# A change to a kernel

A Trainium2 kernel in Tile. Each change is traced through the code before it is run; then its result is given, and at the end why.

## The inputs

From the reference program:

~~~python
kernel_name = 'mk_xattn_seq_d2_seqx_r2_eb1a96'
~~~

The reference program's inputs, by name, type and shape:

~~~text
x: float32 [4, 1024, 1024]
ctx_2048: float32 [4, 64, 1024]
mask_Bx1xSxS2_ff0: float32 [4, 1, 1024, 64]
mask_BxS2_bf1: bool [4, 64]
L0_xattn_Wq: float32 [1024, 1024]
L0_xattn_bq: float32 [1024]
L0_xattn_Wk: float32 [1024, 256]
L0_xattn_bk: float32 [256]
L0_xattn_Wv: float32 [1024, 256]
L0_xattn_bv: float32 [256]
L0_xattn_Wo: float32 [1024, 1024]
L0_xattn_bo: float32 [1024]
L0_xattn_gamma: float32 [1024]
L0_xattn_beta: float32 [1024]
L1_xattn_Wq: float32 [1024, 1024]
L1_xattn_Wk: float32 [1024, 1024]
L1_xattn_Wv: float32 [1024, 1024]
L1_xattn_Wo: float32 [1024, 1024]
L1_xattn_ln_gamma: float32 [1024]
L1_xattn_ln_beta: float32 [1024]
L1_xattn_gate: float32 [1]
~~~

## The kernel

This version passes the check below.

~~~python
from contextlib import ExitStack
import concourse.bass as bass
import concourse.tile as tile
from concourse import mybir
from concourse.masks import make_identity
from concourse._compat import with_exitstack
F32 = mybir.dt.float32
U8 = mybir.dt.uint8
AF = mybir.ActivationFunctionType
ALU = mybir.AluOpType
AX = mybir.AxisListType
P = 128
H = 1024
KC = H // P
HK = KC // 2
HW = H // 2
B = 4
L = 1024
S = 64
NTOK = B * L
SUB = 8
TB = SUB * P
HT = TB // 2
NSUB = NTOK // P
NBLK = NTOK // TB
NPAIR = NSUB // 2
Q = 32
NQ = P // Q
QW = H // NQ
PPB = NPAIR // B
HEADS0 = 32
BY_HEAD = 16
SCALE0 = 1.0 / 32.0**0.5
SCALE1 = 64.0**-0.5
EPS0 = 1e-6
EPS1 = 1e-5
MASKED = -3.0e38
LEAST_MAX = -1.0e38
@with_exitstack
def tile_two_cross_attentions(
    ctx: ExitStack,
    tc: tile.TileContext,
    x: bass.AP,
    cx: bass.AP,
    mask0: bass.AP,
    mask1: bass.AP,
    wq0: bass.AP,
    bq0: bass.AP,
    wk0: bass.AP,
    bk0: bass.AP,
    wv0: bass.AP,
    bv0: bass.AP,
    wo0: bass.AP,
    bo0: bass.AP,
    gamma0: bass.AP,
    beta0: bass.AP,
    wq1: bass.AP,
    wk1: bass.AP,
    wv1: bass.AP,
    wo1: bass.AP,
    gamma1: bass.AP,
    beta1: bass.AP,
    gate: bass.AP,
    y: bass.AP,
):
    nc = tc.nc
    def sub_ap(t):
        return slice(t * P, (t + 1) * P)
    const = ctx.enter_context(tc.tile_pool(name="const", bufs=1))
    dram = ctx.enter_context(tc.tile_pool(name="dram", bufs=1, space=bass.MemoryType.DRAM))
    wpool = ctx.enter_context(tc.tile_pool(name="weights", bufs=7))
    small = ctx.enter_context(tc.tile_pool(name="small", bufs=4))
    ps_wx = ctx.enter_context(tc.tile_pool(name="ps_wx", bufs=4, space=bass.MemoryType.PSUM))
    ps_one = ctx.enter_context(tc.tile_pool(name="ps_one", bufs=2, space=bass.MemoryType.PSUM))
    ps_big = ctx.enter_context(tc.tile_pool(name="ps_big", bufs=1, space=bass.MemoryType.PSUM))
    def big():
        return ps_big.tile([P, 1024], F32, tag="big", name="big")
    def one():
        return ps_one.tile([P, 512], F32, tag="one", name="one")
    def wx():
        return ps_wx.tile([P, 512], F32, tag="wx", name="wx")
    x1 = [dram.tile([2 * P, H], F32, tag=f"x1_{t}", name=f"x1_{t}") for t in range(NPAIR)]
    p0 = [dram.tile([P, 2048], F32, tag=f"p0_{t}", name=f"p0_{t}") for t in range(NSUB)]
    p1 = [dram.tile([2 * P, H], F32, tag=f"p1_{t}", name=f"p1_{t}") for t in range(NPAIR)]
    oTd = [dram.tile([P, KC, 2 * P], F32, tag=f"oT_{t}", name=f"oTd_{t}") for t in range(NPAIR)]
    qTd = [dram.tile([P, KC, TB], F32, tag=f"qT_{t}", name=f"qTd_{t}") for t in range(NBLK)]
    v0d = dram.tile([B * S, 256], F32, tag="v0d", name="v0d")
    kTd = dram.tile([P, KC, B * S], F32, tag="kTd", name="kTd")
    vTd = dram.tile([P, KC, B * S], F32, tag="vTd", name="vTd")
    ad = dram.tile([B, H, H], F32, tag="ad", name="ad")
    bd = dram.tile([B, H, H], F32, tag="bd", name="bd")
    def open_pool(stack, name, bufs, side="left"):
        return stack.enter_context(tc.tile_pool(name=name, bufs=bufs, side=side, reuse_waits="tile"))
    def new_block(tag, name):
        return wpool.tile([P, HK, HW], F32, tag=tag, name=name)
    def block_of(w, i, j, tag, name, turned=False):
        t = new_block(tag, name)
        cols = slice(j * HW, (j + 1) * HW)
        if turned:
            rows = w.rearrange("(a k j) o -> a j k o", a=NQ, j=Q)
            for a in range(NQ):
                nc.sync.dma_start(
                    out=t[a * Q : (a + 1) * Q], in_=rows[a, :, i * HK : (i + 1) * HK, cols]
                )
        else:
            nc.sync.dma_start(
                out=t, in_=w[i * HW : (i + 1) * HW, cols].rearrange("(k p) o -> p k o", p=P)
            )
        return t
    def left_weight(w, tag, name):
        r = {"A11": block_of(w, 0, 0, tag, f"{name}_A11", True)}
        r["A12"] = block_of(w, 1, 0, tag, f"{name}_A12", True)
        r["S2"] = new_block(tag, f"{name}_S2")
        r["S3"] = block_of(w, 0, 1, tag, f"{name}_A21", True)
        r["S1"] = new_block(tag, f"{name}_S1")
        r["S4"] = new_block(tag, f"{name}_S4")
        r["A22"] = block_of(w, 1, 1, tag, f"{name}_A22", True)
        tt = nc.vector.tensor_tensor
        return r, [
            lambda: tt(r["S1"], r["S3"], r["A22"], ALU.add),
            lambda: tt(r["S3"], r["A11"], r["S3"], ALU.subtract),
            lambda: tt(r["S2"], r["S1"], r["A11"], ALU.subtract),
            lambda: tt(r["S4"], r["A12"], r["S2"], ALU.subtract),
        ]
    def right_sums(r):
        tt = nc.vector.tensor_tensor
        return [
            lambda: tt(r["T1"], r["T1"], r["B11"], ALU.subtract),
            lambda: tt(r["T2"], r["B22"], r["T1"], ALU.subtract),
            lambda: tt(r["T3"], r["T2"], r["B11"], ALU.subtract),
            lambda: tt(r["N4"], r["B21"], r["T2"], ALU.subtract),
        ]
    def right_weight(w, tag, name, turned=False):
        r = {"B11": block_of(w, 0, 0, tag, f"{name}_B11", turned)}
        r["T1"] = block_of(w, 0, 1, tag, f"{name}_B12", turned)
        r["B22"] = block_of(w, 1, 1, tag, f"{name}_B22", turned)
        r["B21"] = block_of(w, 1, 0, tag, f"{name}_B21", turned)
        for n in ("T3", "T2", "N4"):
            r[n] = new_block(tag, f"{name}_{n}")
        return r, right_sums(r)
    def run(steps):
        for s in steps:
            s()
    attention = ExitStack()
    kv0pool = open_pool(attention, "kv0", 1, "right")
    early_cm = ExitStack()
    xpools = [open_pool(early_cm, "xrows_0", 4, "right")]
    kv1_cm = ExitStack()
    kv1pool = open_pool(kv1_cm, "kv1", 2, "right")
    scratch_cm = ExitStack()
    scratch = open_pool(scratch_cm, "scratch", 1)
    cnat = []
    for i in range(2):
        t = scratch.tile([P, H], F32, tag="cnat", name=f"ctx_{i}", bufs=2)
        nc.sync.dma_start(out=t, in_=cx[i * P : (i + 1) * P, :])
        cnat.append(t)
    wkv0 = []
    for w, n in ((wk0, "wk0"), (wv0, "wv0")):
        t = wpool.tile([P, KC, 256], F32, tag="wb", name=n)
        nc.sync.dma_start(out=t, in_=w.rearrange("(k p) o -> p k o", p=P))
        wkv0.append(t)
    def constant(ap, shape, name, dt=F32, pool=const):
        t = pool.tile(shape, dt, tag=name, name=name)
        nc.sync.dma_start(out=t, in_=ap)
        return t
    bk_sb = constant(bk0, [P, 2], "bk")
    bv_sb = constant(bv0.partition_broadcast(P), [P, 256], "bv", F32, scratch)
    bq_sb = constant(bq0, [P, KC], "bq")
    gamma1_sb = constant(gamma1, [P, KC], "gamma1")
    beta1_sb = constant(beta1, [P, KC], "beta1")
    mask1_sb = constant(mask1.partition_broadcast(P), [P, B, S], "mask1", U8)
    gate_sb = constant(gate.partition_broadcast(P), [P, 1], "gate")
    w1k = {(i, j): block_of(wk1, i, j, "wb", f"wk1_{i}{j}") for j in range(2) for i in range(2)}
    w1v = {(i, j): block_of(wv1, i, j, "wb", f"wv1_{i}{j}") for j in range(2) for i in range(2)}
    w_q, w_q_sums = left_weight(wq0, "wa", "wq0")
    def load_quarters(t, rows, queue=nc.sync):
        v = rows.rearrange("(u i) (a w) -> a i u w", i=Q, a=NQ)
        for a in range(NQ):
            queue.dma_start(out=t[a * Q : (a + 1) * Q], in_=v[a])
    order = [(blk, i) for blk in range(NBLK) for i in range(4)]
    ahead = []
    free = [4, 2]
    def more_rows():
        while order and free[order[0][0] > 1]:
            blk, i = order.pop(0)
            free[blk > 1] -= 1
            xq = xpools[blk > 1].tile([P, 2 * NQ, QW], F32, tag="x", name=f"xq{blk}_{i}")
            at = blk * TB + i * 2 * P
            load_quarters(xq, x[at : at + 2 * P, :])
            ahead.append(xq)
    def done_with_rows(blk):
        free[blk > 1] += 1
        if len(xpools) > 1 or order[0][0] < 2:
            more_rows()
    more_rows()
    ident = const.tile([P, P], F32, tag="ident", name="ident")
    make_identity(nc, ident)
    key_bias = const.tile([P, B, S], F32, tag="kbias", name="key_bias")
    nc.vector.tensor_copy(key_bias, mask1_sb)
    nc.vector.tensor_scalar(key_bias, key_bias, 1.0, -MASKED, ALU.subtract, ALU.mult)
    def normalize_steps(t, eps, name, late=False):
        st = small.tile([P, 2, 6], F32, tag="st", name=f"st_{name}")
        mv = small.tile([P, 2], F32, tag="mv", name=f"mv_{name}")
        rstd = small.tile([P, 1], F32, tag="rstd", name=f"rstd_{name}")
        def stats(i):
            r = nc.vector.bn_stats(st[:, i, :], t[:, i * 512 : (i + 1) * 512])
            if late:
                tc.keep_in_program_order(r)
        def deviation():
            nc.vector.bn_aggr(mv, st.rearrange("p a b -> p (a b)"))
            nc.vector.tensor_scalar(rstd, mv[:, 1:2], eps, None, ALU.add)
            nc.scalar.activation(rstd, rstd, AF.Sqrt)
        def scale():
            nc.vector.reciprocal(rstd, rstd)
            nc.vector.tensor_scalar(t, t, mv[:, 0:1], rstd, ALU.subtract, ALU.mult)
        return [lambda: stats(0), lambda: stats(1), deviation, scale]
    def transpose_ctx(layer):
        ct = scratch.tile([P, KC, B * S], F32, tag="ct", name=f"ctxT{layer}", bufs=2)
        for k in range(KC):
            ps = one() if k % 2 else wx()
            for i in range(2):
                nc.tensor.transpose(ps[:, i * P : (i + 1) * P], cnat[i][:, sub_ap(k)], ident)
            if layer == 0 and k % 2:
                nc.scalar.copy(ct[:, k, :], ps[:, 0:256])
            elif layer == 0:
                nc.vector.tensor_copy(ct[:, k, :], ps[:, 0:256])
            else:
                nc.vector.tensor_scalar(
                    ct[:, k, :], ps[:, 0:256], gamma1_sb[:, k : k + 1], beta1_sb[:, k : k + 1],
                    ALU.mult, ALU.add,
                )
        return ct
    kv0 = kv0pool.tile([P, 2048], F32, tag="kv0", name="kv0")
    nc.gpsimd.memset(kv0, 0.0)
    k0bd = kv0[:, 0:1024].rearrange("p (b c n) -> p b c n", b=B, c=2)
    v0bd = kv0[:, 1024:2048].rearrange("p (b c i n) -> p b c i n", b=B, c=2, i=2)
    ct = transpose_ctx(0)
    for c in range(2):
        ps = one()
        for k in range(KC):
            nc.tensor.matmul(
                ps[:, 0:256], wkv0[0][:, k, sub_ap(c)], ct[:, k, :], start=(k == 0), stop=(k == KC - 1)
            )
        for j in range(4):
            q = slice(j * 32, (j + 1) * 32)
            nc.vector.tensor_scalar(
                k0bd[q, :, c, (j % 2) * S : (j % 2 + 1) * S], ps[q, 0:256].rearrange("p (b s) -> p b s", b=B),
                bk_sb[q, c : c + 1], SCALE0, ALU.add, ALU.mult,
            )
    for i in range(2):
        run(normalize_steps(cnat[i], EPS1, f"ctx{i}", True))
    for bb in range(2):
        ps = one()
        for k in range(KC):
            nc.tensor.matmul(
                ps[:, 0:256], ct[:, k, sub_ap(bb)], wkv0[1][:, k, :],
                start=(k == 0), stop=(k == KC - 1),
            )
        v = scratch.tile([P, 256], F32, tag="v0", name=f"v0_{bb}", bufs=2)
        nc.vector.tensor_tensor(v, ps[:, 0:256], bv_sb, ALU.add)
        nc.sync.dma_start(out=v0d[sub_ap(bb), :], in_=v)
    for e in range(2):
        for i in range(2):
            j = 2 * i + e
            for c in range(2):
                at = c * P + j * 32
                nc.sync.dma_start(
                    out=v0bd[e * S : (e + 1) * S, :, c, i, e * 32 : (e + 1) * 32],
                    in_=v0d[:, at : at + 32].rearrange("(b s) d -> s b d", b=B),
                )
    ct = transpose_ctx(1)
    kv1 = []
    for w, dst, n in ((w1k, kTd, "k1"), (w1v, vTd, "v1")):
        kvT = kv1pool.tile([P, KC, B * S], F32, tag="k1", name=n)
        for c in range(KC):
            ps = one() if c % 2 else wx()
            for k in range(KC):
                nc.tensor.matmul(
                    ps[:, 0:256], w[k // HK, c // HK][:, k % HK, sub_ap(c % HK)], ct[:, k, :],
                    start=(k == 0), stop=(k == KC - 1),
                )
            nc.scalar.copy(kvT[:, c, :], ps[:, 0:256])
        kv1.append((dst, kvT))
    tanh_gate = const.tile([P, 1], F32, tag="tanh", name="tanh_gate")
    nc.scalar.activation(tanh_gate, gate_sb, AF.Tanh)
    run(w_q_sums)
    def two():
        b = big()
        return [b[:, 0:512], b[:, 512:1024]]
    def turn(nat, dst, banks=None):
        for h in range(2):
            ps = banks[h] if banks else one()
            for k in range(HK):
                nc.tensor.transpose(ps[:, sub_ap(k)], nat[:, sub_ap(h * HK + k)], ident)
            nc.scalar.copy(dst(h), ps.rearrange("p (k l) -> p k l", k=HK))
    def turn_quarters(t, dst, ks):
        k0, k1 = ks
        nc.vector.transpose(
            dst.rearrange("p k (u i) -> p k u i", i=Q),
            t[:, :, k0 * Q : k1 * Q].rearrange("p u (k j) -> p k u j", j=Q),
        )
    def left_out(o, pool, name):
        a11, a21 = o[:, 0:HK, 0:P], o[:, 0:HK, P : 2 * P]
        a12, a22 = o[:, HK:KC, 0:P], o[:, HK:KC, P : 2 * P]
        s = {n: pool.tile([P, HK, P], F32, tag=n, name=f"{n}_{name}") for n in ("S1", "S2", "S4")}
        nc.vector.tensor_tensor(s["S1"], a21, a22, ALU.add)
        nc.vector.tensor_tensor(s["S2"], s["S1"], a11, ALU.subtract)
        nc.vector.tensor_tensor(a21, a11, a21, ALU.subtract)
        nc.vector.tensor_tensor(s["S4"], a12, s["S2"], ALU.subtract)
        return {"A11": a11, "A12": a12, "A22": a22, "S3": a21, **s}
    def project(a, w, r, fill, bias=None, tail=None):
        fresh = set()
        def product(bank, s, m, first, last):
            for k in range(HK):
                nc.tensor.matmul(
                    bank, a[s][:, k, :], w[m][:, k, :],
                    start=first and k == 0, stop=last and k == HK - 1, skip_group_check=True,
                )
        def add(u, n, bank):
            at = r[u][:, n * 512 : (n + 1) * 512]
            if bias is None or (u, n) in fresh:
                nc.vector.tensor_tensor(at, bank, at, ALU.add)
            else:
                fresh.add((u, n))
                at = at.rearrange("p (h s) -> p h s", s=S)
                nc.vector.tensor_tensor(
                    at, bank.rearrange("p (h s) -> p h s", s=S),
                    bias.unsqueeze(1).to_broadcast([P, 512 // S, S]), ALU.add,
                )
        share = -(-len(fill) // 7)
        def others():
            for _ in range(min(share, len(fill))):
                fill.pop(0)()
        X, V = wx(), wx()
        product(X, "A11", "B11", True, False)
        add(0, 0, X)
        others()
        product(X, "S2", "T2", False, False)
        add(1, 0, X)
        others()
        product(V, "S3", "T3", True, False)
        add(1, 1, V)
        others()
        product(X, "S1", "T1", False, False)
        add(1, 1, X)
        others()
        product(X, "S4", "B22", False, True)
        add(0, 1, X)
        others()
        if tail:
            tail()
        product(V, "A22", "N4", False, True)
        add(1, 0, V)
        others()
        W = wx()
        product(W, "A12", "B21", True, True)
        add(0, 0, W)
        others()
    def softmax_front(s, floor, name, late=False):
        mx = small.tile([P, 16], F32, tag="mx", name=f"mx_{name}")
        def largest():
            r = nc.vector.tensor_reduce(mx, s, AX.X, ALU.max)
            if late:
                tc.keep_in_program_order(r)
            if floor:
                nc.vector.tensor_scalar(mx, mx, LEAST_MAX, None, ALU.max)
        def powers():
            nc.vector.tensor_tensor(s, s, mx.unsqueeze(2).to_broadcast([P, 16, S]), ALU.subtract)
            nc.scalar.activation(s, s, AF.Exp)
        return [largest, powers]
    def softmax_back(s, name, by_chunk=None):
        sm = small.tile([P, 16], F32, tag="sm", name=f"sm_{name}")
        def total():
            nc.vector.tensor_reduce(sm, s, AX.X, ALU.add)
            nc.vector.reciprocal(sm, sm)
        def divide():
            if by_chunk is None:
                nc.vector.tensor_tensor(s, s, sm.unsqueeze(2).to_broadcast([P, 16, S]), ALU.mult)
                return
            for a in range(NQ):
                h = slice(a * 4, (a + 1) * 4)
                nc.vector.tensor_tensor(
                    by_chunk.rearrange("p (c e a j) -> p a c e j", e=2, a=NQ, j=Q)[:, a],
                    s[:, h].rearrange("p c (e j) -> p c e j", e=2),
                    sm[:, h].unsqueeze(2).unsqueeze(3).to_broadcast([P, 4, 2, Q]),
                    ALU.mult,
                )
        return [total, divide]
    scratch_cm.close()
    queries_cm = ExitStack()
    xpools.append(open_pool(queries_cm, "xrows_1", 2))
    etmp = open_pool(queries_cm, "etmp", 2)
    def rows0(blk):
        r = {
            n: new_block("wb", f"x{n}_{blk}") for n in ("B11", "B21", "T1", "B22", "T3", "T2", "N4")
        }
        sums = right_sums(r)
        taken = []
        def turn_into(name, xq, i, h):
            at = slice(i % 2 * 2 * P, (i % 2 + 1) * 2 * P)
            turn_quarters(xq, r[name][:, :, at], (h * HK, (h + 1) * HK))
        def first_half():
            for i in range(2):
                xq = ahead.pop(0)
                turn_into("B11", xq, i, 0)
                turn_into("B21", xq, i, 1)
                done_with_rows(blk)
        def b12():
            for i in range(2, 4):
                taken.append(ahead.pop(0))
                turn_into("T1", taken[-1], i, 0)
            sums[0]()
        def b22():
            for i in range(2, 4):
                turn_into("B22", taken.pop(0), i, 1)
                done_with_rows(blk)
            run(sums[1:])
        return r, {17: first_half, 25: b12, 26: b22}
    def query_steps(blk, rows):
        kept = [{} for _ in range(HK)]
        def product(bank, a, b, i, first, last):
            for k in range(HK):
                nc.tensor.matmul(
                    bank, w_q[a][:, k, sub_ap(i)], rows[b][:, k, :],
                    start=first and k == 0, stop=last and k == HK - 1, skip_group_check=True,
                )
        def keep(name, bank, i, h):
            t = kept[i][name] = etmp.tile(
                [P, HT], F32, tag=name if name == "z" else "t", name=f"{name}_{blk}_{i}",
                bufs=2 if name == "z" else 3,
            )
            m = h * HK + i
            nc.scalar.activation(t, bank, AF.Identity, bias=bq_sb[:, m : m + 1])
        def put(name, i, h, u):
            nc.sync.dma_start(out=qTd[blk][:, h * HK + i, u * HT : (u + 1) * HT], in_=kept[i][name])
        def add(name, bank, i, h, u):
            nc.vector.tensor_tensor(kept[i][name], bank, kept[i][name], ALU.add)
            put(name, i, h, u)
        def p1(i):
            X = kept[i]["X"] = wx()
            product(X, "A11", "B11", i, True, False)
            keep("e", X, i, 0)
        def p2(i):
            W = wx()
            product(W, "A12", "B21", i, True, True)
            add("e", W, i, 0, 0)
        def p6(i):
            product(kept[i]["X"], "S2", "T2", i, False, False)
            keep("z", kept[i]["X"], i, 1)
        def p7(i):
            V = kept[i]["V"] = wx()
            product(V, "S3", "T3", i, True, False)
        def p5(i):
            product(kept[i]["X"], "S1", "T1", i, False, False)
            keep("u", kept[i]["X"], i, 1)
            add("u", kept[i]["V"], i, 1, 1)
        def p4(i):
            product(kept[i]["V"], "A22", "N4", i, False, True)
            add("z", kept[i]["V"], i, 1, 0)
        def p3(i):
            product(kept[i]["X"], "S4", "B22", i, False, True)
            keep("f", kept[i]["X"], i, 0)
            put("f", i, 0, 1)
        order = [(p1, 0), (p2, 0)]
        for i in range(HK):
            order += [(p1, i + 1), (p2, i + 1)] if i + 1 < HK else []
            order += [(p, i) for p in (p6, p7, p5, p3, p4)]
        return [lambda p=p, i=i: p(i) for p, i in order]
    probs = {}
    def by_turning(t):
        return t < NSUB - SUB - 3
    queries = {}
    def load_queries(t):
        q = qpool.tile([P, KC, P], F32, tag="q", name=f"q0_{t}")
        nc.sync.dma_start(out=q, in_=qTd[t // SUB][:, :, sub_ap(t % SUB)])
        m = small.tile([P, 2, S], F32, tag="m0", name=f"m0_{t}", bufs=2)
        nc.sync.dma_start(out=m, in_=mask0[sub_ap(t), :].unsqueeze(1).to_broadcast([P, 2, S]))
        queries[t] = q, m
    def attend0(t):
        b = t * P // L
        q, mask = queries.pop(t)
        s = probs[t] = spool.tile([P, 2048], F32, tag="s", name=f"s0_{t}")
        if by_turning(t):
            quarters = s.rearrange("p (a k l) -> p a k l", a=NQ, k=16)
            heads = s.rearrange("p (e h k l) -> p e k h l", e=2, h=2, k=16)
        else:
            quarters = s.rearrange("p (k a l) -> p a k l", a=NQ, k=16)
            heads = s.rearrange("p (k e h l) -> p e k h l", e=2, h=2, k=16)
        mx = small.tile([P, 2, 16], F32, tag="mx0", name=f"mx_0_{t}")
        sm = small.tile([P, 2, 16], F32, tag="sm0", name=f"sm_0_{t}")
        n = BY_HEAD if by_turning(t) else 0
        def wide(v):
            return v.unsqueeze(2).unsqueeze(3).to_broadcast([P, v.shape[-1], 2, Q])
        def front(c):
            ps = big()
            for g in range(4):
                for i in range(2):
                    on, at = slice(i * 64, (i + 1) * 64), i * 512 + g * P
                    nc.tensor.matmul(
                        ps[:, at : at + P], q[on, c * 4 + g, :], k0bd[on, b, c, :],
                        start=True, stop=True,
                    )
            nc.vector.tensor_tensor(
                quarters[:, :, c * 8 : (c + 1) * 8], ps.rearrange("p (k a l) -> p a k l", a=NQ, l=Q),
                mask.rearrange("p e (h l) -> p (e h) l", h=2).unsqueeze(2).to_broadcast([P, NQ, 8, Q]),
                ALU.add,
            )
        def largest(e):
            nc.vector.tensor_reduce(mx[:, e], heads[:, e], AX.XY, ALU.max, negate=True)
            k = slice(0 if e else n, 16)
            if k.start < 16:
                nc.vector.tensor_tensor(heads[:, e, k], heads[:, e, k], wide(mx[:, e, k]), ALU.add)
        def some(lo, hi):
            for k in range(lo, hi):
                nc.scalar.activation(
                    heads[:, 0, k], heads[:, 0, k], AF.Exp, bias=mx[:, 0, k : k + 1],
                    accum_out=sm[:, 0, k : k + 1],
                )
        def others(e):
            k = slice(0 if e else n, 16)
            if k.start < 16:
                nc.scalar.activation(heads[:, e, k], heads[:, e, k], AF.Exp)
        def total(e):
            k = slice(0 if e else n, 16)
            if k.start < 16:
                nc.vector.tensor_reduce(sm[:, e, k], heads[:, e, k], AX.XY, ALU.add)
            nc.vector.reciprocal(sm[:, e], sm[:, e])
        def divide(e):
            nc.vector.tensor_tensor(heads[:, e], heads[:, e], wide(sm[:, e]), ALU.mult)
        exps = [lambda lo=lo: some(lo, min(lo + 4, n)) for lo in range(0, n, 4)]
        exps = exps[:1] + [lambda: others(1)] + exps[1:] if n else [lambda: others(0), lambda: others(1)]
        return front, largest, exps, total, divide
    def outputs0(t):
        b = t * P // L
        s = probs.pop(t)
        pTs = {}
        if by_turning(t):
            pq = pqpool.tile([P, NQ, 512], F32, tag="pq", name=f"pq0_{t}")
            v = p0[t].rearrange("(u i) (a w) -> a i u w", i=Q, a=NQ)
            for a in range(NQ):
                nc.gpsimd.dma_start(out=pq[a * Q : (a + 1) * Q], in_=v[a])
        def flip(c):
            pT = pTs[c] = ppool.tile([P, 8, P], F32, tag="pT", name=f"pT0_{t}_{c}")
            if by_turning(t):
                turn_quarters(pq, pT, (c * 8, (c + 1) * 8))
                return
            for i in range(2):
                ps = one()
                for g in range(4):
                    nc.tensor.transpose(ps[:, sub_ap(g)], s[:, sub_ap((c * 2 + i) * 4 + g)], ident)
                nc.scalar.copy(pT[:, i * 4 : (i + 1) * 4].rearrange("p g l -> p (g l)"), ps)
        def values(c):
            ps = one()
            for i in range(2):
                nc.tensor.matmul(
                    ps[i * 64 : (i + 1) * 64, :], v0bd[:, b, c, i, :],
                    pTs[c][:, i * 4 : (i + 1) * 4].rearrange("p g l -> p (g l)"),
                    start=True, stop=True,
                )
            oT = opool.tile([P, 4, P], F32, tag="oT", name=f"oT0_{t}_{c}")
            nc.scalar.copy(oT.rearrange("p g l -> p (g l)"), ps)
            nc.sync.dma_start(out=oTd[t // 2][:, c * 4 : (c + 1) * 4, sub_ap(t % 2)], in_=oT)
        return flip, values
    def mix(t, steps):
        front, largest, exps, total, divide = attend0(t)
        first = t % SUB == 0
        steps = list(steps)
        places = 6 if first else 5
        def other():
            nonlocal places
            for _ in range(-(-len(steps) // places)):
                steps.pop(0)()
            places -= 1
        def powers(n):
            for _ in range(n):
                if exps:
                    exps.pop(0)()
        if first:
            other()
        front(0)
        if t:
            flip, values = outputs0(t - 1)
        if (t + 1) % SUB:
            load_queries(t + 1)
        other()
        front(1)
        largest(0)
        powers(1)
        largest(1)
        powers(1)
        other()
        if t:
            flip(0)
            flip(1)
        powers(1)
        other()
        powers(2)
        total(1)
        divide(1)
        if t:
            values(0)
        other()
        powers(len(exps))
        total(0)
        divide(0)
        if t:
            values(1)
        other()
        if (t + 1) % SUB == 0 and t + 1 < NSUB:
            load_queries(t + 1)
        if by_turning(t):
            nc.gpsimd.dma_start(out=p0[t], in_=probs[t])
    rows, fills = rows0(0)
    run(fills.values())
    for dst, kvT in kv1:
        nc.sync.dma_start(out=dst, in_=kvT)
    kv1_cm.close()
    steps = query_steps(0, rows)
    rows, fills = rows0(1)
    for n, step in enumerate(steps):
        step()
        if n in fills:
            fills[n]()
    early_cm.close()
    qpool = open_pool(attention, "q0", 2, "right")
    spool = open_pool(attention, "scores", 2, "right")
    pqpool = open_pool(attention, "probsq", 2, "right")
    ppool = open_pool(attention, "probsT", 2, "right")
    opool = open_pool(attention, "outT", 3, "right")
    load_queries(0)
    for blk in range(NBLK - 1):
        steps = query_steps(blk + 1, rows)
        if blk + 2 < NBLK:
            rows, fills = rows0(blk + 2)
            def both(n, fills=fills, steps=steps):
                steps[n]()
                if n in fills:
                    fills[n]()
            steps = [lambda n=n: both(n) for n in range(28)]
        for i in range(SUB):
            lo, hi = i * 7 // 2, (i + 1) * 7 // 2
            mix(blk * SUB + i, steps[lo:hi] if i < SUB - 1 else steps[lo:])
    queries_cm.close()
    fold_cm = ExitStack()
    fold = open_pool(fold_cm, "fold", 1)
    early_cm = ExitStack()
    early = open_pool(early_cm, "early", 1)
    def chunk(w, k, name):
        t = wpool.tile([P, H], F32, tag="wb", name=f"{name}_{k}")
        nc.sync.dma_start(out=t, in_=w[sub_ap(k), :])
        return t
    def folded_queries(kT, wch, k):
        wT = wpool.tile([P, KC, P], F32, tag="wb", name=f"wq1T_{k}")
        st = [wpool.tile([P, B, 512], F32, tag="wb", name=f"a_{k}_{n}") for n in range(2)]
        def first():
            turn(wch, lambda h: wT[:, h * HK : (h + 1) * HK, :])
        def heads(cc):
            banks = [wx(), wx()]
            for c2 in range(2):
                c = 2 * cc + c2
                for e in range(2):
                    q = slice(e * S, (e + 1) * S)
                    nc.tensor.matmul(
                        banks[e][:, c2 * 256 : (c2 + 1) * 256], wT[q, c, :], kT[q, c, :],
                        start=True, stop=True,
                    )
            at = st[cc // 2].rearrange("p b (c e s) -> p c e b s", e=2, s=S)
            for e in range(2):
                nc.scalar.activation(
                    at[:, (cc % 2) * 2 : (cc % 2) * 2 + 2, e],
                    banks[e].rearrange("p (c b s) -> p c b s", c=2, b=B), AF.Copy, scale=SCALE1,
                )
            if cc % 2:
                n = cc // 2
                nc.sync.dma_start(
                    out=ad[:, sub_ap(k), n * 512 : (n + 1) * 512].rearrange("b p o -> p b o"), in_=st[n]
                )
        return [first] + [lambda cc=cc: heads(cc) for cc in range(4)]
    def folded_values(vT, wch, c):
        def keys(bp):
            st = wpool.tile([P, 2, H], F32, tag="wb", name=f"b_{c}_{bp}")
            for n in range(2):
                banks = two() if n else [one(), one()]
                for e in range(2):
                    q = slice(e * S, (e + 1) * S)
                    nc.tensor.matmul(
                        banks[e], vT[q, c, sub_ap(bp)], wch[q, n * 512 : (n + 1) * 512],
                        start=True, stop=True,
                    )
                for e in range(2):
                    nc.scalar.activation(
                        st[:, e, n * 512 : (n + 1) * 512], banks[e], AF.Copy, scale=tanh_gate[:, 0:1]
                    )
            for b2 in range(2):
                nc.sync.dma_start(
                    out=bd[bp * 2 + b2, sub_ap(c), :].rearrange("(e s) o -> s e o", e=2),
                    in_=st[b2 * S : (b2 + 1) * S],
                )
        return [lambda bp=bp: keys(bp) for bp in range(2)]
    def load_outputs(pair):
        o = (o2pool if pair else early).tile([P, KC, 2 * P], F32, tag="o2", name=f"o2_{pair}")
        nc.sync.dma_start(out=o, in_=oTd[pair])
        r = []
        for u in range(2):
            t = pair * 2 + u
            ru = (rpool.tile([P, H], F32, tag="r", name=f"r_{t}") if pair
                  else early.tile([P, H], F32, tag="r", name=f"r_{t}", bufs=2))
            nc.sync.dma_start(out=ru, in_=x[sub_ap(t), :])
            nc.gpsimd.tensor_tensor(ru, ru, bo_sb, ALU.add)
            r.append(ru)
        return o, r
    kT = fold.tile([P, KC, B * S], F32, tag="kvT", name="kT")
    nc.sync.dma_start(out=kT, in_=kTd)
    wch = chunk(wq1, 0, "wq1")
    w_o, w_o_sums = right_weight(wo0, "wa", "wo0")
    bo_sb = constant(bo0.partition_broadcast(P), [P, H], "bo", F32, fold)
    for i in range(SUB):
        ahead = chunk(wq1, i + 1, "wq1") if i + 1 < KC else None
        mix((NBLK - 1) * SUB + i, folded_queries(kT, wch, i))
        wch = ahead
        if i == 3:
            run(w_o_sums)
        if i == 5:
            first_outputs = load_outputs(0)
    flip, values = outputs0(NSUB - 1)
    for part in (flip, values):
        for c in range(2):
            part(c)
    attention.close()
    last_cm = ExitStack()
    inner = ExitStack()
    lpool = open_pool(inner, "left", 1, "right")
    o2pool = open_pool(inner, "o2", 2, "right")
    stage = ExitStack()
    rpool = open_pool(stage, "res", 6, "right")
    c2 = open_pool(stage, "const2", 1, "right")
    gamma0_sb, beta0_sb = (
        constant(ap.partition_broadcast(P), [P, H], n, F32, c2)
        for ap, n in ((gamma0, "gamma0"), (beta0, "beta0"))
    )
    vT = fold.tile([P, KC, B * S], F32, tag="kvT", name="vT")
    nc.sync.dma_start(out=vT, in_=vTd)
    def close_rows(pair, r):
        def last(u):
            t = pair * 2 + u
            nc.gpsimd.tensor_tensor(r[u], r[u], gamma0_sb, ALU.mult)
            nc.gpsimd.tensor_tensor(r[u], r[u], beta0_sb, ALU.add)
            nc.sync.dma_start(out=x1[pair][sub_ap(u), :], in_=r[u])
        steps = []
        for u in range(2):
            steps += normalize_steps(r[u], EPS0, f"0_{pair * 2 + u}", True) + [lambda u=u: last(u)]
        return steps
    lefts = {}
    def load_x1(pair):
        xq = xqpool.tile([P, 2 * NQ, QW], F32, tag="xq", name=f"xq1_{pair}")
        load_quarters(xq, x1[pair])
        return xq
    def turn_x1(pair, xq, pool=None, tag="xT"):
        xT = (pool or xTpool).tile([P, KC, 2 * P], F32, tag=tag, name=f"xT_{pair}")
        def half(h):
            turn_quarters(xq, xT[:, h * HK : (h + 1) * HK, :], (h * HK, (h + 1) * HK))
        def blocks():
            lefts[pair] = left_out(xT, lpool if pool else lxpool, f"x_{pair}")
        return [lambda: half(0), lambda: half(1), blocks]
    fill = []
    ahead_o, ahead_r = first_outputs
    ahead_a = left_out(ahead_o, lpool, "0_0")
    wch = chunk(wo1, 0, "wo1")
    for pair in range(NPAIR):
        r, a = ahead_r, ahead_a
        if pair + 1 < NPAIR:
            ahead_o, ahead_r = load_outputs(pair + 1)
        if pair < KC:
            ahead_w = chunk(wo1, pair + 1, "wo1") if pair + 1 < KC else None
            fill += folded_values(vT, wch, pair)
            wch = ahead_w
        if pair == KC + 1:
            w_a, w_a_sums = right_weight(ad[0], "wb", "a0", True)
        if pair in (NPAIR - 3, NPAIR - 2):
            fill += w_a_sums[0:2] if pair == NPAIR - 3 else w_a_sums[2:4]
        if pair == 2:
            early_cm.close()
            xTpool = open_pool(last_cm, "x1T", 1)
            lxpool = open_pool(last_cm, "leftx", 1)
            xqpool = open_pool(last_cm, "x1q", 1)
        if pair == NPAIR - 4:
            xq = load_x1(1)
        if pair == NPAIR - 3:
            fill += turn_x1(1, xq)
        def tail():
            nonlocal ahead_a
            if pair + 1 < NPAIR:
                ahead_a = left_out(ahead_o, lpool, f"0_{pair + 1}")
            else:
                turned[2]()
        project(a, w_o, r, fill, tail=tail)
        fill = close_rows(pair, r)
        if pair == NPAIR - 2:
            xq = load_x1(0)
            turned = turn_x1(0, xq, o2pool, "o2")
            fill = turned[:2] + fill
    w_b, w_b_sums = right_weight(bd[0], "wa", "b0", True)
    xq = load_x1(2)
    run(fill)
    stage.close()
    spool = open_pool(last_cm, "scores1", 4)
    pqpool = open_pool(last_cm, "p1q", 1)
    scores = {}
    def score(pair, fill):
        if pair:
            s = [spool.tile([P, H], F32, tag="s", name=f"s1_{pair}_{u}") for u in range(2)]
        else:
            both = o2pool.tile([P, 2, H], F32, tag="o2", name="s1_0")
            s = [both[:, u] for u in range(2)]
        project(lefts.pop(pair), w_a, s, fill, key_bias[:, pair // PPB, :])
        scores[pair] = [su.rearrange("p (h s) -> p h s", s=S) for su in s]
    def softmax1(pair):
        s = scores[pair]
        steps = []
        if pair in (0, NPAIR - 1):
            at_once[pair] = pqpool.tile([P, 2, H], F32, tag="pq", name=f"pn_{pair}")
        for u in range(2):
            steps += softmax_front(s[u], True, f"1_{pair}_{u}", pair == 0)
        for u in range(2):
            total, divide = softmax_back(
                s[u], f"1_{pair}_{u}", at_once[pair][:, u] if pair in at_once else None
            )
            def end(u=u, total=total, divide=divide):
                total()
                divide()
                if pair not in at_once:
                    nc.scalar.dma_start(
                        out=p1[pair][sub_ap(u), :], in_=s[u].rearrange("p h s -> p (h s)")
                    )
            steps.append(end)
        return steps
    def new_pT(pair):
        return ppool.tile([P, KC, 2 * P], F32, tag="pT", name=f"pT1_{pair}")
    def turn_at_once(pair):
        pT = new_pT(pair)
        del scores[pair]
        for u in range(2):
            turn(
                at_once[pair][:, u], lambda h: pT[:, h * HK : (h + 1) * HK, sub_ap(u)],
                two() if u else None,
            )
        return left_out(pT, lppool, f"p_{pair}")
    probs1 = {}
    at_once = {}
    def turn_p(pair):
        scores.pop(pair)
        pq = pqpool.tile([P, 2 * NQ, QW], F32, tag="pq", name=f"pq_{pair}")
        load_quarters(pq, p1[pair], nc.scalar)
        pT = new_pT(pair)
        def half(h):
            turn_quarters(pq, pT[:, h * HK : (h + 1) * HK, :], (h * HK, (h + 1) * HK))
        def blocks():
            probs1[pair] = left_out(pT, lppool, f"p_{pair}")
        return [lambda: half(0), lambda: half(1), blocks]
    score(0, w_b_sums)
    score(1, softmax1(0))
    inner.close()
    ppool = open_pool(last_cm, "probsT1", 1, "right")
    lppool = open_pool(last_cm, "leftp", 1, "right")
    rpool = open_pool(last_cm, "res1", 4, "right")
    probs1[0] = turn_at_once(0)
    for pair in range(NPAIR):
        r = []
        for u in range(2):
            ru = rpool.tile([P, H], F32, tag="r", name=f"r1_{pair}_{u}")
            nc.sync.dma_start(out=ru, in_=x1[pair][sub_ap(u), :])
            r.append(ru)
        fill = []
        if pair + 2 < NPAIR:
            fill += turn_x1(pair + 2, xq)
        if pair + 1 < NPAIR:
            fill += softmax1(pair + 1)
        if (pair + 2) % PPB == 0 and pair + 2 < NPAIR:
            b = (pair + 2) // PPB
            w_a, w_a_sums = right_weight(ad[b], "wb", f"a{b}", True)
            fill += w_a_sums
        project(probs1.pop(pair), w_b, r, fill)
        if (pair + 1) % PPB == 0 and pair + 1 < NPAIR:
            b = (pair + 1) // PPB
            w_b, w_b_sums = right_weight(bd[b], "wa", f"b{b}", True)
        else:
            w_b_sums = []
        for u in range(2):
            nc.sync.dma_start(out=y[(pair * 2 + u) * P : (pair * 2 + u + 1) * P, :], in_=r[u])
        if pair + 3 < NPAIR:
            xq = load_x1(pair + 3)
        if pair + 2 < NPAIR:
            score(pair + 2, w_b_sums[:3] + turn_p(pair + 1) + w_b_sums[3:])
        elif pair + 1 < NPAIR:
            probs1[pair + 1] = turn_at_once(pair + 1)
    last_cm.close()
    fold_cm.close()
def kernel(**inputs):
    import numpy as np
    import concourse.bacc as bacc
    from concourse.bass_utils import run_bass_kernel_spmd
    given = {k: np.asarray(v) for k, v in inputs.items()}
    def heads0(a, axis):
        shape = a.shape
        a = a.reshape(*shape[:axis], 2, 4, 4, 32, *shape[axis + 1 :])
        return np.swapaxes(a, axis + 1, axis + 2).reshape(shape)
    def columns(a):
        return a.reshape(-1, P).T
    ins = {
        "x": given["x"].reshape(NTOK, H),
        "ctx": given["ctx_2048"].reshape(B * S, H),
        "mask0": given["mask_Bx1xSxS2_ff0"].reshape(NTOK, S),
        "mask1": given["mask_BxS2_bf1"],
        "wq0": heads0(given["L0_xattn_Wq"], 1),
        "bq0": columns(heads0(given["L0_xattn_bq"], 0)),
        "wk0": given["L0_xattn_Wk"],
        "bk0": columns(given["L0_xattn_bk"]),
        "wv0": given["L0_xattn_Wv"],
        "bv0": given["L0_xattn_bv"],
        "wo0": heads0(given["L0_xattn_Wo"], 0),
        "bo0": given["L0_xattn_bo"],
        "gamma0": given["L0_xattn_gamma"],
        "beta0": given["L0_xattn_beta"],
        "wq1": given["L1_xattn_Wq"].T,
        "wk1": given["L1_xattn_Wk"].T,
        "wv1": given["L1_xattn_Wv"].T,
        "wo1": given["L1_xattn_Wo"].T,
        "gamma1": columns(given["L1_xattn_ln_gamma"]),
        "beta1": columns(given["L1_xattn_ln_beta"]),
        "gate": given["L1_xattn_gate"],
    }
    nc = bacc.Bacc("TRN2", target_bir_lowering=False, num_devices=1)
    arrays, args = {}, []
    for name, a in ins.items():
        a = np.ascontiguousarray(a)
        arrays[f"in_{name}_dram"] = a
        args.append(
            nc.dram_tensor(f"in_{name}_dram", a.shape, mybir.dt.from_np(a.dtype), kind="ExternalInput").ap()
        )
    args.append(nc.dram_tensor("out_dram", (NTOK, H), F32, kind="ExternalOutput").ap())
    with tile.TileContext(nc) as tc:
        tile_two_cross_attentions(tc, *args)
    r = run_bass_kernel_spmd(nc, [arrays], core_ids=[0])
    return r.results[0]["out_dram"].reshape(B, L, H)
~~~

## The check

Each version is built for the chip and then run in the instruction-level simulator with its race detector on. The run must end, and the outputs must be finite and agree with the reference within bounds. A version can fail by a data race, a semaphore race, a deadlock, NaN or inf, wrong values, a read of memory that it has not written, or a refusal by the build. The simulator fills memory that was never written with NaN and refuses most reads of bytes that still belong to an earlier tile. Tile gives a tile its slot at its first write; tiles of one tag take their slots in the order in which the code first writes them, while other ready work may be reordered; a deadlock over slots is found when the kernel is built.

## Change 1, to the kernel above

~~~diff
--- before.py
+++ after.py
@@ -71,12 +71,11 @@
     wpool = ctx.enter_context(tc.tile_pool(name="weights", bufs=7))
     small = ctx.enter_context(tc.tile_pool(name="small", bufs=4))
     ps_wx = ctx.enter_context(tc.tile_pool(name="ps_wx", bufs=4, space=bass.MemoryType.PSUM))
-    ps_one = ctx.enter_context(tc.tile_pool(name="ps_one", bufs=2, space=bass.MemoryType.PSUM))
-    ps_big = ctx.enter_context(tc.tile_pool(name="ps_big", bufs=1, space=bass.MemoryType.PSUM))
+    ps_big = ctx.enter_context(tc.tile_pool(name="ps_big", bufs=2, space=bass.MemoryType.PSUM))
     def big():
         return ps_big.tile([P, 1024], F32, tag="big", name="big")
     def one():
-        return ps_one.tile([P, 512], F32, tag="one", name="one")
+        return big()[:, 0:512]
     def wx():
         return ps_wx.tile([P, 512], F32, tag="wx", name="wx")
     x1 = [dram.tile([2 * P, H], F32, tag=f"x1_{t}", name=f"x1_{t}") for t in range(NPAIR)]
@@ -287,9 +286,8 @@
     def two():
         b = big()
         return [b[:, 0:512], b[:, 512:1024]]
-    def turn(nat, dst, banks=None):
-        for h in range(2):
-            ps = banks[h] if banks else one()
+    def turn(nat, dst):
+        for h, ps in enumerate(two()):
             for k in range(HK):
                 nc.tensor.transpose(ps[:, sub_ap(k)], nat[:, sub_ap(h * HK + k)], ident)
             nc.scalar.copy(dst(h), ps.rearrange("p (k l) -> p k l", k=HK))
@@ -535,6 +533,7 @@
         s = probs.pop(t)
         pTs = {}
         if by_turning(t):
+            nc.gpsimd.dma_start(out=p0[t], in_=s)
             pq = pqpool.tile([P, NQ, 512], F32, tag="pq", name=f"pq0_{t}")
             v = p0[t].rearrange("(u i) (a w) -> a i u w", i=Q, a=NQ)
             for a in range(NQ):
@@ -544,42 +543,43 @@
             if by_turning(t):
                 turn_quarters(pq, pT, (c * 8, (c + 1) * 8))
                 return
-            for i in range(2):
-                ps = one()
+            for i, ps in enumerate(two()):
                 for g in range(4):
                     nc.tensor.transpose(ps[:, sub_ap(g)], s[:, sub_ap((c * 2 + i) * 4 + g)], ident)
                 nc.scalar.copy(pT[:, i * 4 : (i + 1) * 4].rearrange("p g l -> p (g l)"), ps)
-        def values(c):
-            ps = one()
-            for i in range(2):
-                nc.tensor.matmul(
-                    ps[i * 64 : (i + 1) * 64, :], v0bd[:, b, c, i, :],
-                    pTs[c][:, i * 4 : (i + 1) * 4].rearrange("p g l -> p (g l)"),
-                    start=True, stop=True,
-                )
-            oT = opool.tile([P, 4, P], F32, tag="oT", name=f"oT0_{t}_{c}")
-            nc.scalar.copy(oT.rearrange("p g l -> p (g l)"), ps)
-            nc.sync.dma_start(out=oTd[t // 2][:, c * 4 : (c + 1) * 4, sub_ap(t % 2)], in_=oT)
+        def values():
+            oT = opool.tile([P, KC, P], F32, tag="oT", name=f"oT0_{t}")
+            for c, ps in enumerate(two()):
+                for i in range(2):
+                    nc.tensor.matmul(
+                        ps[i * 64 : (i + 1) * 64, :], v0bd[:, b, c, i, :],
+                        pTs[c][:, i * 4 : (i + 1) * 4].rearrange("p g l -> p (g l)"),
+                        start=True, stop=True,
+                    )
+                nc.scalar.copy(oT[:, c * 4 : (c + 1) * 4, :].rearrange("p g l -> p (g l)"), ps)
+            nc.sync.dma_start(out=oTd[t // 2][:, :, sub_ap(t % 2)], in_=oT)
         return flip, values
-    def mix(t, steps):
+    turned = {}
+    def mix(t, count):
         front, largest, exps, total, divide = attend0(t)
-        first = t % SUB == 0
-        steps = list(steps)
-        places = 6 if first else 5
+        places = 5
         def other():
-            nonlocal places
-            for _ in range(-(-len(steps) // places)):
-                steps.pop(0)()
+            nonlocal count, places
+            for _ in range(-(-count // places)):
+                next(work)
+                count -= 1
             places -= 1
         def powers(n):
             for _ in range(n):
                 if exps:
                     exps.pop(0)()
-        if first:
-            other()
+        def values(u):
+            if u in turned:
+                turned.pop(u)[1]()
+        def flip(u):
+            for c in range(2):
+                turned[u][0](c)
         front(0)
-        if t:
-            flip, values = outputs0(t - 1)
         if (t + 1) % SUB:
             load_queries(t + 1)
         other()
@@ -589,27 +589,24 @@
         largest(1)
         powers(1)
         other()
-        if t:
-            flip(0)
-            flip(1)
+        if t and not by_turning(t - 1):
+            flip(t - 1)
         powers(1)
         other()
         powers(2)
+        values(t - 2)
         total(1)
         divide(1)
-        if t:
-            values(0)
+        if t and not by_turning(t - 1):
+            values(t - 1)
         other()
+        if t and by_turning(t - 1):
+            flip(t - 1)
         powers(len(exps))
         total(0)
         divide(0)
-        if t:
-            values(1)
+        turned[t] = outputs0(t)
         other()
-        if (t + 1) % SUB == 0 and t + 1 < NSUB:
-            load_queries(t + 1)
-        if by_turning(t):
-            nc.gpsimd.dma_start(out=p0[t], in_=probs[t])
     rows, fills = rows0(0)
     run(fills.values())
     for dst, kvT in kv1:
@@ -624,27 +621,10 @@
     early_cm.close()
     qpool = open_pool(attention, "q0", 2, "right")
     spool = open_pool(attention, "scores", 2, "right")
-    pqpool = open_pool(attention, "probsq", 2, "right")
+    pqpool = open_pool(attention, "probsq", 1, "right")
     ppool = open_pool(attention, "probsT", 2, "right")
-    opool = open_pool(attention, "outT", 3, "right")
+    opool = open_pool(attention, "outT", 2, "right")
     load_queries(0)
-    for blk in range(NBLK - 1):
-        steps = query_steps(blk + 1, rows)
-        if blk + 2 < NBLK:
-            rows, fills = rows0(blk + 2)
-            def both(n, fills=fills, steps=steps):
-                steps[n]()
-                if n in fills:
-                    fills[n]()
-            steps = [lambda n=n: both(n) for n in range(28)]
-        for i in range(SUB):
-            lo, hi = i * 7 // 2, (i + 1) * 7 // 2
-            mix(blk * SUB + i, steps[lo:hi] if i < SUB - 1 else steps[lo:])
-    queries_cm.close()
-    fold_cm = ExitStack()
-    fold = open_pool(fold_cm, "fold", 1)
-    early_cm = ExitStack()
-    early = open_pool(early_cm, "early", 1)
     def chunk(w, k, name):
         t = wpool.tile([P, H], F32, tag="wb", name=f"{name}_{k}")
         nc.sync.dma_start(out=t, in_=w[sub_ap(k), :])
@@ -680,7 +660,7 @@
         def keys(bp):
             st = wpool.tile([P, 2, H], F32, tag="wb", name=f"b_{c}_{bp}")
             for n in range(2):
-                banks = two() if n else [one(), one()]
+                banks = two()
                 for e in range(2):
                     q = slice(e * S, (e + 1) * S)
                     nc.tensor.matmul(
@@ -709,23 +689,59 @@
             nc.gpsimd.tensor_tensor(ru, ru, bo_sb, ALU.add)
             r.append(ru)
         return o, r
-    kT = fold.tile([P, KC, B * S], F32, tag="kvT", name="kT")
-    nc.sync.dma_start(out=kT, in_=kTd)
-    wch = chunk(wq1, 0, "wq1")
-    w_o, w_o_sums = right_weight(wo0, "wa", "wo0")
-    bo_sb = constant(bo0.partition_broadcast(P), [P, H], "bo", F32, fold)
+    def other_work(rows):
+        nonlocal fold, early, bo_sb, w_o, first_outputs
+        for blk in range(1, NBLK):
+            steps = query_steps(blk, rows)
+            fills = {}
+            if blk + 1 < NBLK:
+                rows, fills = rows0(blk + 1)
+            for n, step in enumerate(steps):
+                step()
+                if n in fills:
+                    fills[n]()
+                if n == len(steps) - 1:
+                    load_queries(blk * SUB)
+                yield
+        queries_cm.close()
+        fold = open_pool(fold_cm, "fold", 1)
+        early = open_pool(early_cm, "early", 1)
+        kT = fold.tile([P, KC, B * S], F32, tag="kvT", name="kT")
+        nc.sync.dma_start(out=kT, in_=kTd)
+        wch = chunk(wq1, 0, "wq1")
+        w_o, w_o_sums = right_weight(wo0, "wa", "wo0")
+        bo_sb = constant(bo0.partition_broadcast(P), [P, H], "bo", F32, fold)
+        for k in range(KC):
+            ahead = chunk(wq1, k + 1, "wq1") if k + 1 < KC else None
+            for step in folded_queries(kT, wch, k):
+                step()
+                yield
+            wch = ahead
+            if k == 3:
+                run(w_o_sums)
+            if k == 5:
+                first_outputs = load_outputs(0)
+    fold_cm, early_cm = ExitStack(), ExitStack()
+    fold = early = bo_sb = w_o = first_outputs = None
+    work = other_work(rows)
+    AHEAD = 4
+    def go_on(n):
+        for _ in range(n):
+            next(work)
+    n = 28 * (NBLK - 1) - AHEAD
+    go_on(AHEAD)
+    last = NSUB - SUB
+    for t in range(last):
+        mix(t, (t + 1) * n // last - t * n // last)
+    go_on(2 * AHEAD)
+    n = 5 * KC - 2 * AHEAD
     for i in range(SUB):
-        ahead = chunk(wq1, i + 1, "wq1") if i + 1 < KC else None
-        mix((NBLK - 1) * SUB + i, folded_queries(kT, wch, i))
-        wch = ahead
-        if i == 3:
-            run(w_o_sums)
-        if i == 5:
-            first_outputs = load_outputs(0)
-    flip, values = outputs0(NSUB - 1)
-    for part in (flip, values):
-        for c in range(2):
-            part(c)
+        mix(last + i, (i + 1) * n // SUB - i * n // SUB)
+    next(work, None)
+    flip, values = turned.pop(NSUB - 1)
+    for c in range(2):
+        flip(c)
+    values()
     attention.close()
     last_cm = ExitStack()
     inner = ExitStack()
@@ -840,10 +856,7 @@
         pT = new_pT(pair)
         del scores[pair]
         for u in range(2):
-            turn(
-                at_once[pair][:, u], lambda h: pT[:, h * HK : (h + 1) * HK, sub_ap(u)],
-                two() if u else None,
-            )
+            turn(at_once[pair][:, u], lambda h: pT[:, h * HK : (h + 1) * HK, sub_ap(u)])
         return left_out(pT, lppool, f"p_{pair}")
     probs1 = {}
     at_once = {}
~~~

### Trace

1. Hunks, in the diff's order.
   - PSUM pools: `ps_one` (2 slots) goes, `ps_big` gets `bufs=2`, and `one()` returns half of a `big` tile.
   - `turn` takes both banks from `two()`.
   - `outputs0`: the `p0[t]` store moves in here. `flip` takes its banks from `two()`. `values` covers both chunks with one `two()` and one `oT` of [P, KC, P].
   - `mix`: takes a count. Work comes from the generator `work`, and the results of `outputs0` wait in `turned`. `flip(t-1)`, `values(t-2)` and `values(t-1)` get new places.
   - Pools: `probsq` goes 2 to 1, `outT` 3 to 2.
   - The block loop and the folding loop become `other_work`; `folded_values` uses `two()` for both halves; `turn_at_once` drops its banks argument.

2. PSUM space. `wx` has 4 slots of one 2 KiB bank, and `big` has 2 slots of [P, 1024] fp32, which is two banks each. The total is 4 + 4 = 8 banks, the number per partition that the Trainium skill's PSUM page gives. Each matmul output stays in one half, so within one bank. It fits.

3. SBUF space. One `pq` slot is 4 × 512 × 4 = 8 KiB, so `probsq` shrinks by 8 KiB. `outT` goes from 3 × 2 KiB to 2 × 4 KiB, which adds 2 KiB. Net, the right side is 6 KiB smaller.

4. Are the generator's counts right? There are 28 × 3 = 84 query steps. `go_on(4)` plus the 80 shared over 24 tiles makes 84. The folding part has 5 × 8 = 40 yields: `go_on(8)` plus 32 over 8 tiles. In each `mix` there are five `other()` calls, and the last takes `ceil(count/1)`, so every count is used up. `next(work, None)` then ends the generator. No StopIteration arises early.

5. Are the queries loaded before use? `load_queries(8)` comes with step 28. Before `mix(7)`, 4 + 7·80//24 = 4 + 23 = 27 steps have run, so step 28 is its first. `load_queries(16)` is step 56; `mix(15)` runs steps 55 to 57. `load_queries(24)` is step 84, the last of `mix(23)`. In each case `queries.pop(t)` finds its entry in the following `mix`, and the last `put` to `qTd[blk]` is written before the load. Names such as `fold`, `early`, `bo_sb` and `first_outputs` are bound in the enclosing function before the generator starts, and `first_outputs` is set after k = 5.

6. DRAM round trip. `nc.gpsimd.dma_start(out=p0[t], in_=s)` is followed by the four loads from `p0[t]`. One queue does not order them, but `p0[t]` is a tracked tile, so the semaphore wait is generated. `s` is read after `divide(0)`, at the end of `mix(t)`.

7. `pq` with one slot: `pq0_t` is first written at the end of `mix(t)` by `turned[t] = outputs0(t)`. `pq0_{t-1}` was read by `flip(t - 1)` a few lines earlier in the same `mix`. The order is right, so one slot suffices.

8. `pT` has 2 slots (`open_pool(attention, "probsT", 2, "right")`), and one flip uses both, for c = 0 and c = 1. First trips: `mix(1)` flips 0 late. `mix(2)` runs `values(0)`, then late `flip(1)`, so slots are read before reuse. A middle trip, t = 10: `values(8)` precedes `flip(9)`. That holds while `by_turning(t - 1)` is true.

9. The switch of kind. `by_turning(t)` is `t < NSUB - SUB - 3`, so 32 − 8 − 3 = 21: tiles 0 to 20 turn by the DRAM round trip and VectorE, 21 onward by the PE.
   - `mix(21)`: t − 1 = 20 is by turning. `values(19)` runs, then the late `flip(20)` fills both `pT` slots with `pT0_20_0` and `pT0_20_1`. `values(20)` does not run here, because its line is guarded by `not by_turning(t - 1)`.
   - `mix(22)`: t − 1 = 21 is not by turning, so the early `flip(t - 1)` runs as `flip(21)`, and only afterwards does `values(t - 2)` run as `values(20)`.

10. Can scheduling rescue that order? `flip(21)` writes `pT0_21_0` with `nc.scalar.copy(pT[:, i * 4 : ...], ps)`, and this copy needs a `pT` slot. Both belong to tile 20 until `values(20)` has read them. Other ready work may be moved ahead, so the question is whether `values(20)` can become ready while the copy is held.

11. It cannot, because of PSUM. `values(20)` opens with `enumerate(two())`, a `big` tile. Its predecessors under that tag in `mix(22)` are, in first-write order: `front(0)`, `front(1)`, `flip(21)` c = 0, `flip(21)` c = 1, then `values(20)`. The two fronts free their slots after the VectorE additions. The transposes of c = 0 take one slot and those of c = 1 the other. Each is freed only after its `nc.scalar.copy` into `pT`. The tile of `values(20)` comes third for two slots, and first writes under one tag keep code order, so it cannot overtake.

12. The cycle: copy into `pT0_21_0` waits for a `pT` slot; that waits for the matmuls of `values(20)` reading `pT0_20_0` or `pT0_20_1`; those wait for a `big` slot; that waits for the copies of `flip(21)`. No schedule opens it. The former code had flip and values of one tile in the same `mix`, so no newer `pT` was asked for before the older was read.

13. Remaining places. After t = 22, `flip(t-1)` and `values(t-1)` share one `mix`, so only the switch is affected. `folded_values` takes one `big` per half and evacuates it at once. `turn` does likewise with `two()`. `one()` users in the prologue use half a `big` tile, evacuated by one operation or by the four quarter operations, with nothing held across. `transpose_ctx` alternates with `wx`. None of these holds a bank against itself.

14. Weighing: space, counts, query loads and the DRAM path close. The one fault is the slot cycle in `mix(22)`, certain on every schedule. It should come out while the kernel is built, before any value can be compared. The forecast is a deadlock.

Verdict before the run: it deadlocks (chance of passing: 4 in 100).

### Result

The version deadlocked.

~~~text
DeadlockException: Deadlock detected!
Tile vT_4214 (needed by I-4215, InstDMACopy from kernel.py::758) is waiting for a slot of tag 'kvT' of pool 'fold' (bufs=1); all of that tag's slots are held by kT_3160.
Tile m0_25_3275 (needed by I-3276, InstDMACopy from kernel.py::475) is waiting for a slot of tag 'm0' of pool 'small' (bufs=2); all of that tag's slots are held by m0_23_2969, m0_24_3147.
Tile pT0_21_0_3000 (needed by I-3006, InstTensorCopy from kernel.py::549) is waiting for a slot of tag 'pT' of pool 'probsT' (bufs=2); all of that tag's slots are held by pT0_20_0_2947, pT0_20_1_2949.
Tile big_3031 (needed by I-3032, InstMatmult from kernel.py::554) is waiting for a slot of tag 'big' (without tag= or offset=, a tile's tag is its name) of pool 'ps_big' (bufs=2); all of that tag's slots are held by big_3001, big_3013.
Tile q0_25_3273 (needed by I-3274, InstDMACopy from kernel.py::473) is waiting for a slot of tag 'q' of pool 'q0' (bufs=2); all of that tag's slots are held by q0_23_2967, q0_24_3145.
If the tiles on a line above must be live at the same time, raise bufs= for their tag or give some of them another tag.
  line 954, in kernel: with tile.TileContext(nc) as tc:
~~~

## Trying a fix

Steps 9 to 12 found it. In the message, pT0_21_0 waits on pT0_20_0 and pT0_20_1, and big_3031, the bank pair that values(20) needs, waits behind big_3001 and big_3013 of flip(21). Values of tile 20 must come before that flip.

~~~diff
--- before.py
+++ after.py
@@ -591,4 +591,5 @@
         other()
         if t and not by_turning(t - 1):
+            values(t - 2)
             flip(t - 1)
         powers(1)
~~~

In mix(22), values(20) now takes a big slot freed by the fronts, reads both pT tiles and pops its entry, so flip(21) finds slots and the later call does nothing. From mix(23) on the added call finds no entry. Counts and space stay unchanged. The kT, m0 and q0 lines look downstream of the big queue. What remains is a fault in the folding or final stages that the deadlock hid. Chance of passing: 88 in 100.

The patched version passed the check.

The run confirms the order: with `values(t - 2)` ahead of the early flip, the build ends and the outputs agree, so no fault lay hidden in the folding or final stages as far as the check sees; the patched version was not run on a chip. It cures the fault and keeps the whole change. It gives up only the later place of `values(20)` in `mix(22)`.

## Why change 1 failed

Tiles of one tag are first written in code order, so a consumer that needs a slot of one tag must not stand behind a producer that holds every slot of that tag while it waits for the consumer's own inputs to be released. Before the change, each `mix` flipped and read one and the same tile, which kept `flip` and `values` in step for both kinds. The delayed `values(t - 2)` removed that protection at the switch of kind.

On a chip. The build stops while the instructions are being ordered, so no program exists and nothing reaches a chip.

The trace in hindsight. The forecast was right, and by the true cause. Steps 9 to 12 decided it, and step 10 asked the question that step 11 settles: whether scheduling could rescue the order. Recounted, the 84 query steps, 40 folding steps, 8 PSUM banks, 27 steps before `mix(7)` and the range 55 to 57 in `mix(15)` hold, as do the space sums in steps 2 and 3. The failing run did not reach a check of step 6, the `p0[t]` round trip; the patched version did, and passed. Its pass also agrees with step 13, which confined the fault to the switch.

To carry over. When a software pipeline delays a consumer by one trip for one kind of tile and not for the other, run the trip where the kind switches, and list for each tag which tiles hold the slots when the next tile asks for one.
